# A change to a kernel

A Trainium2 kernel in Tile for eight cores. Each change is traced through the code before it is run; then its result is given, and at the end why.

## The inputs

From the reference program:

~~~python
kernel_name = 'mk_decoder_postln_d1_seqx_r4_1db7b8'
~~~

The reference program's inputs, by name, type and shape, before any split over the cores:

~~~text
x: bfloat16 [8, 512, 256]
ctx_1024: bfloat16 [8, 512, 256]
L0_attn_Wq: bfloat16 [256, 256]
L0_attn_Wkv: bfloat16 [256, 512]
L0_attn_q_g: bfloat16 [16]
L0_attn_q_b: bfloat16 [16]
L0_attn_k_g: bfloat16 [16]
L0_attn_k_b: bfloat16 [16]
L0_attn_Wwin: bfloat16 [256, 32]
L0_attn_bwin: bfloat16 [32]
L0_attn_Wout: bfloat16 [256, 256]
L0_ffn_router_w: bfloat16 [8, 256]
L0_ffn_expert_w1: bfloat16 [8, 1024, 256]
L0_ffn_expert_w2: bfloat16 [8, 256, 1024]
~~~

## The kernel

This version passes the check below.

~~~python
import concourse.bass as bass
import concourse.tile as tile
from concourse import mybir
from concourse.libnrt import PhysicalAddress, get_dma_mask_from_physical, logical_to_physical_core_id
F32 = mybir.dt.float32
BF = mybir.dt.bfloat16
AF = mybir.ActivationFunctionType
OP = mybir.AluOpType
AX = mybir.AxisListType
CORES = ("core_a", "core_b", "hbm")
NW = 17
KB = 48
EPS = 1e-5
def input_shard_spec():
    return {"x": (CORES, None, None), "ctx_1024": (CORES, None, None)}
def kernel(tc, ins, outs):
    nc = tc.nc
    ins = {k: (v[:] if len(v.shape) == 1 else v[:, :] if len(v.shape) == 2 else v[:, :, :]) for k, v in ins.items()}
    x = ins["x"].flatten_outer_dims()
    ctx = ins["ctx_1024"].flatten_outer_dims()
    out = outs[0][:, :, :]
    V, S, G, T, SY = nc.vector, nc.scalar, nc.gpsimd, nc.tensor, nc.sync
    with tc.sbuf_pool(name="cst", bufs=1) as C, \
         tc.sbuf_pool(name="wk", bufs=2) as W, \
         tc.psum_pool(name="ps", bufs=7) as PS, \
         tc.psum_pool(name="po", bufs=1) as PO, \
         tc.tile_pool(name="dr", bufs=1, space=bass.MemoryType.DRAM) as DR:
        def ps(shape=(128, 512), dt=F32):
            t = PS.tile([128, 512] if dt == F32 else [128, 1024], dt, tag="ps", name="ps")
            return t
        xT = C.tile([128, 2, 512], BF, name="xT")
        SY.dma_start(out=xT[:], in_=x[:, :], transpose=True)
        wwin = C.tile([128, 2, 32], BF, name="wwin")
        S.dma_start(out=wwin[:], in_=ins["L0_attn_Wwin"].rearrange("(k p) n -> p k n", p=128))
        wkv = C.tile([128, 2, 512], BF, name="wkv")
        S.dma_start(out=wkv[:], in_=ins["L0_attn_Wkv"].rearrange("(k p) n -> p k n", p=128))
        wq = C.tile([128, 2, 256], BF, name="wq")
        SY.dma_start(out=wq[:], in_=ins["L0_attn_Wq"].rearrange("(k p) n -> p k n", p=128))
        bwin = C.tile([1, 32], BF, name="bwin")
        SY.dma_start(out=bwin[:], in_=ins["L0_attn_bwin"].unsqueeze(0))
        gb4 = C.tile([16, 4], BF, name="gb4")
        with nc.allow_non_contiguous_dma(reason="four 16-vectors"):
            for i, nm in enumerate(["k_g", "k_b", "q_g", "q_b"]):
                SY.dma_start(out=gb4[:, i:i + 1], in_=ins["L0_attn_" + nm].unsqueeze(1))
        ident = C.tile([128, 128], BF, name="ident")
        V.memset(ident[:], 1.0)
        G.affine_select(ident[:], ident[:], pattern=[[-1, 128]], compare_op=OP.is_equal, fill=0.0, base=0, channel_multiplier=1)
        bm = C.tile([128, 8, 16], BF, name="bm")
        V.memset(bm[:], 1.0 / 16)
        G.affine_select(bm[:], bm[:], pattern=[[-16, 8], [0, 16]], compare_op=OP.is_ge, fill=0.0, base=0, channel_multiplier=1)
        G.affine_select(bm[:], bm[:], pattern=[[16, 8], [0, 16]], compare_op=OP.is_ge, fill=0.0, base=15, channel_multiplier=-1)
        bmf = bm[:].rearrange("p a b -> p (a b)")
        cm = C.tile([128, 128], BF, name="cm")
        V.tensor_sub(cm[:], ident[:], bmf)
        hm = C.tile([128, 4], F32, name="hm")
        V.tensor_add(hm[:], bm[:, 0:4, 0], bm[:, 4:8, 0])
        V.tensor_scalar(hm[:], hm[:], 16.0, None, OP.mult)
        rep = C.tile([16, 8, 16], BF, name="rep")
        V.tensor_copy(rep[:], ident[0:16, 0:16].unsqueeze(1).broadcast_to([16, 8, 16]))
        ones = C.tile([128, 128], BF, name="ones")
        V.memset(ones[:], 1.0)
        epsc = C.tile([128, 1], F32, name="epsc")
        V.memset(epsc[:], EPS)
        nhalf = C.tile([128, 1], F32, name="nhalf")
        V.memset(nhalf[:], -0.5)
        rr = C.tile([128, 9], F32, name="rr")
        G.iota(rr[:], pattern=[[1, 9]], base=0, channel_multiplier=0, allow_small_or_imprecise_dtypes=True)
        zr = C.tile([8, 16, 17], BF, name="zr")
        V.memset(zr[:], 0.0)
        V.memset(zr[:, :, 16], 1.0)
        km = C.tile([128, 2, 4, 528], BF, name="km")
        V.memset(km[:, :, :, 0:8], 0.0)
        V.memset(km[:, :, :, 520:528], 0.0)
        vs = C.tile([128, 4, 16, 17], BF, name="vs")
        V.memset(vs[:, :, :, 16], 1.0)
        every = C.tile([128, 8, 4, 256], BF, name="every")
        spare = every[:].rearrange("p r t n -> p (r t n)")[:, 16 * 272:]
        neg = spare[:, 1152:1920]
        V.memset(neg, -1e9)
        vbf = C.tile([128, 16 * 272], BF, name="vb")
        vb = vbf[:].rearrange("p (a b c d) -> p a b c d", a=16, b=8, c=2)
        V.memset(vbf[:].bitcast(F32), 0.0)
        eb = C.tile([128, 2, 16, 64], BF, name="eb")
        V.memset(eb[:].rearrange("p a b c -> p (a b c)").bitcast(F32), 0.0)
        pw = ps()
        for t in range(4):
            for k in range(2):
                T.matmul(pw[:, t * 32:(t + 1) * 32], xT[:, k, t * 128:(t + 1) * 128], wwin[:, k, :], start=(k == 0), stop=False)
            T.matmul(pw[:, t * 32:(t + 1) * 32], ones[0:1, :], bwin[:], start=False, stop=True)
        wp = C.tile([128, 4, 32], F32, name="wp")
        S.activation(wp[:], pw[:, 0:128].rearrange("p (t n) -> p t n", t=4), AF.Silu)
        th = C.tile([128, 4, 32], F32, name="th")
        S.activation(th[:], wp[:], AF.Tanh, scale=0.5)
        wid = C.tile([128, 4, 16], F32, name="wid")
        V.tensor_scalar(wid[:], th[:, :, 0:16], 4.0, 4.5, OP.mult, OP.add)
        shp = C.tile([128, 4, 16], F32, name="shp")
        V.tensor_scalar(shp[:], th[:, :, 16:32], 4.75, 5.25, OP.mult, OP.add)
        z = spare[:, 0:1152].bitcast(F32).rearrange("p (t w h) -> p t w h", t=4, w=9)
        V.tensor_tensor(z, wid[:].unsqueeze(2).broadcast_to([128, 4, 9, 16]),
                        rr[:].unsqueeze(1).unsqueeze(3).broadcast_to([128, 4, 9, 16]), OP.subtract)
        V.tensor_tensor(z, z, shp[:].unsqueeze(2).broadcast_to([128, 4, 9, 16]), OP.mult)
        S.activation(z, z, AF.Tanh, scale=0.5)
        pen = C.tile([128, 4, NW, 16], BF, name="pen")
        V.tensor_scalar(pen[:, :, 8:17], z, -1.0, 5000.0, OP.add, OP.mult)
        G.tensor_copy(pen[:, :, 0:8], pen[:, :, 16:8:-1])
        sil = []
        for i, wt in enumerate((wkv, wq)):
            for c in range(2):
                p = ps()
                for k in range(2):
                    T.matmul(p[:], wt[:, k, c * 128: (c + 1) * 128], xT[:, k, :], start=(k == 0), stop=(k == 1))
                s_ = W.tile([128, 512], BF, tag="silu", name="silu", bufs=4)
                S.activation(s_[:], p[:], AF.Silu)
                sil.append((i, c, s_))
        for t in range(0, 4, 2):
            p = ps()
            for j in range(2):
                for k in range(2):
                    T.matmul(p[:, j * 256:(j + 1) * 256], xT[:, k, (t + j) * 128:(t + j + 1) * 128], wkv[:, k, 256:512], start=(k == 0), stop=(k == 1))
            for j in range(2):
                S.activation(vs[:, t + j, :, 0:16], p[:, j * 256:(j + 1) * 256].rearrange("p (h d) -> p h d", h=16), AF.Silu)
        gbf = C.tile([128, 4], F32, name="gbf")
        pg = ps()
        T.matmul(pg[:, 0:4], rep[:].rearrange("p a b -> p (a b)"), gb4[:], start=True, stop=True)
        V.tensor_scalar(gbf[:, 2:4], pg[:, 2:4], 0.25, None, OP.mult)
        V.tensor_copy(gbf[:, 0:2], pg[:, 0:2])
        pd = DR.tile([512, KB * 16], BF, name="pd")
        vd = DR.tile([528, 272], BF, name="vd")
        for t in range(4):
            G.dma_start(out=pd[t * 128:(t + 1) * 128, :], in_=neg)
        G.dma_start(out=vd[0:8, :], in_=zr[:].rearrange("p h d -> p (h d)"))
        G.dma_start(out=vd[520:528, :], in_=zr[:].rearrange("p h d -> p (h d)"))
        pb = C.tile([128, 4, KB, 16], BF, name="pb")
        for t in range(4):
            dst = bass.AP(pd.tensor, pd.offset + t * 128 * KB * 16, [[32 * KB * 16, 4], [(KB + 1) * 16, 32], [1, NW * 16]])
            G.dma_start(out=dst, in_=pen[:, t].rearrange("p w h -> p (w h)"))
        G.dma_start(out=vd[8:520, :].rearrange("(t p) n -> p t n", p=128), in_=vs[:].rearrange("p t h d -> p t (h d)"))
        for t in range(0, 4, 2):
            SY.dma_start(out=pb[:, t:t + 2].rearrange("p t k h -> p t (k h)"), in_=pd[t * 128:(t + 2) * 128, :].rearrange("(t p) n -> p t n", p=128))
        vr = every[:].rearrange("p r t n -> p (r t n)")[:, 0:16 * 272].rearrange("p (b h d) -> p b h d", b=16, h=16)
        for o in (0, 64):
            vsrc = bass.AP(vd.tensor, vd.offset, [[272, KB], [32 * 272, 16], [1, 272]])
            SY.dma_start(out=vr[o:o + KB].rearrange("p b h d -> p b (h d)"), in_=vsrc)
        for u in range(2):
            for i, o in enumerate((0, 64)):
                G.tensor_copy(vb[o:o + KB, 8 * u:8 * u + 8, :, i, :], vr[o:o + KB, 8 * u:8 * u + 8, i::2, :])
        qn = C.tile([128, 2, 512], BF, name="qn")
        lnt = W.tile([128, 2, 8, 256], BF, tag="P8", name="P8", bufs=1)
        lns = lnt[:].rearrange("p a b c -> p (a b c)").bitcast(F32).rearrange("p (n s) -> p n s", n=4)
        pcs = []
        for n, (i, c, s_) in enumerate(sil):
            pc = ps()
            T.matmul(pc[:], cm[:], s_[:], start=True, stop=True)
            sq = W.tile([128, 512], BF, tag="sq", name="sq")
            if n % 2:
                S.activation(sq[:], pc[:], AF.Square)
            else:
                V.tensor_copy(sq[:], pc[:])
                V.tensor_tensor(sq[:], sq[:], sq[:], OP.mult)
            pv = ps()
            T.matmul(pv[:], bmf, sq[:], start=True, stop=True)
            S.activation(lns[:, n], pv[:], AF.Ln, bias=epsc[:])
            pcs.append(pc)
        hbuf = C.tile([128, 2, 8, 256], BF, name="hbuf")
        hb2 = hbuf[:].rearrange("p a b c -> p a (b c)")
        rs, tm = [hb2[:, i].rearrange("p (n s) -> p n s", n=4) for i in range(2)]
        for lo, hi in ((0, 288), (288, 512)):
            S.activation(rs[:, :, lo:hi], lns[:, :, lo:hi], AF.Exp, scale=-0.5)
            for n in (0, 2, 1, 3):
                i, c = n // 2, n % 2
                V.scalar_tensor_tensor(tm[:, n, lo:hi], pcs[n][:, lo:hi], gbf[:, 2 * i:2 * i + 1], rs[:, n, lo:hi], OP.mult, OP.mult)
                bcol = gbf[:, 2 * i + 1:2 * i + 2]
                if i == 1:
                    V.tensor_scalar(qn[:, c, lo:hi], tm[:, n, lo:hi], bcol, None, OP.add)
                else:
                    for v in range(4):
                        (G if v == 3 else V).tensor_scalar(km[:, c, v, 8 + lo:8 + hi], tm[:, n, lo:hi], bcol, hm[:, v:v + 1], OP.add, OP.mult)
        ctxT = C.tile([128, 2, 512], BF, name="ctxT")
        SY.dma_start(out=ctxT[:], in_=ctx[:, :], transpose=True)
        xtok = C.tile([128, 4, 256], BF, name="xtok")
        SY.dma_start(out=xtok[:], in_=x.rearrange("(t p) n -> p t n", p=128))
        ctok = C.tile([128, 4, 256], BF, name="ctok")
        SY.dma_start(out=ctok[:], in_=ctx.rearrange("(t p) n -> p t n", p=128))
        wout = C.tile([128, 2, 256], BF, name="wout")
        SY.dma_start(out=wout[:], in_=ins["L0_attn_Wout"].rearrange("(k p) n -> p k n", p=128))
        rw8 = C.tile([8, 256], BF, name="rw8")
        SY.dma_start(out=rw8[:], in_=ins["L0_ffn_router_w"])
        w1T = C.tile([128, 8, 2, 1024], BF, name="w1T")
        w2T = C.tile([128, 8, 8, 256], BF, name="w2T")
        for e in range(8):
            for dst, nm in ((w1T, "w1"), (w2T, "w2")):
                d = SY.dma_start(out=dst[:, e], in_=ins["L0_ffn_expert_" + nm][e], transpose=True)
                if e:
                    tc.keep_in_program_order(d)
        cneg = C.tile([128, 128], BF, name="cneg")
        G.memset(cneg[:], 0.0)
        G.affine_select(cneg[:], cneg[:], pattern=[[-1, 128]], compare_op=OP.is_ge, fill=-1e10, base=0, channel_multiplier=1)
        rw = C.tile([128, 2, 8], F32, name="rw")
        prw = ps(dt=BF)
        for k in range(2):
            T.transpose(prw[:, k * 8:(k + 1) * 8], rw8[:, k * 128:(k + 1) * 128], ident[0:8, 0:8])
        V.tensor_copy(rw[:], prw[:, 0:16].rearrange("p (k e) -> p k e", k=2))
        identf = C.tile([128, 128], F32, name="identf")
        G.tensor_copy(identf[:], ident[:])
        tri = C.tile([128, 128], BF, name="tri")
        G.memset(tri[:], 1.0)
        G.affine_select(tri[:], tri[:], pattern=[[1, 128]], compare_op=OP.is_ge, fill=0.0, base=0, channel_multiplier=-1)
        io = C.tile([128, 256], BF, name="io")
        G.iota(io[:], pattern=[[1, 256]], base=1, channel_multiplier=0, allow_small_or_imprecise_dtypes=True)
        tw = C.tile([128, 4, 8, 2], BF, name="tw")
        for j in range(2):
            G.iota(tw[:, j::2, :, 0], pattern=[[0, 2], [0, 8]], base=128 * j + 1, channel_multiplier=1, allow_small_or_imprecise_dtypes=True)
        Mk = C.tile([128, 4, 8], BF, name="Mk")
        x2h = C.tile([128, 4, 256], BF, name="x2h")
        x2l = C.tile([128, 4, 256], BF, name="x2l")
        ybuf = C.tile([128, 2, 2, 256], BF, name="ybuf")
        yT = C.tile([128, 2, 2, 256], BF, name="yT")
        G.memset(yT[:].rearrange("p a b c -> p (a b c)").bitcast(F32), 0.0)
        G.memset(hbuf[:].rearrange("p a b c -> p (a b c)").bitcast(F32), 0.0)
        G.memset(ybuf[:].rearrange("p a b c -> p (a b c)").bitcast(F32), 0.0)
        mine = C.tile([128, 4, 256], BF, name="mine")
        def ln_stats(src):
            st = W.tile([128, 6], F32, tag="bst", name="bst", bufs=4)
            mv = W.tile([128, 2], F32, tag="bmv", name="bmv", bufs=4)
            V.bn_stats(st[:], src)
            V.bn_aggr(mv[:], st[:])
            r = W.tile([128, 1], F32, tag="r2", name="r2", bufs=4)
            G.tensor_scalar(r[:], mv[:, 1:2], EPS, None, OP.add)
            G.tensor_tensor(r[:], r[:], nhalf[:], OP.pow)
            return mv, r
        def norm(dst, src, mv, r, eng=V):
            eng.tensor_scalar(dst, src, mv[:, 0:1], r[:], OP.subtract, OP.mult)
        def transpose2(dst, src, dt=BF):
            p = ps(dt=dt)
            for k in range(2):
                T.transpose(p[:, k * 128:(k + 1) * 128], src[:, k * 128:(k + 1) * 128], (ident if dt == BF else identf)[:])
            S.activation(dst, p[:, 0:256].rearrange("p (k n) -> p k n", k=2), AF.Copy)
        def attn(t):
            E = eb[:, t % 2].rearrange("p (c g j) k -> p g c j k", c=2, g=2)
            pbt = pb[:, t].rearrange("p k (c g j) -> p g c j k", c=2, g=2)
            mx = W.tile([128, 2, 8], BF, tag="mx", name="mx", bufs=4)
            scs = []
            for g in range(2):
                sc = ps()
                scs.append(sc)
                T.matmul(sc[:, 0:384].rearrange("p (c j k) -> p c j k", c=2, j=4), ident[:], pbt[:, g], start=True, stop=True)
                for c in range(2):
                    for b in range(4):
                        o = t * 128 + b * 32
                        T.matmul(sc[b * 32:(b + 1) * 32, c * 192:(c + 1) * 192].rearrange("p (j k) -> p j k", j=4),
                                 qn[64 * g:64 * g + 64, c, o:o + 32], km[64 * g:64 * g + 64, c, :, o:o + KB],
                                 start=False, stop=True, skip_group_check=True)
            for g in range(2):
                s3 = scs[g][:, 0:384].rearrange("p (h k) -> p h k", k=KB)
                V.tensor_reduce(mx[:, g], s3, AX.X, OP.max, negate=True)
                T.matmul(scs[g][:, 0:384], ident[:], mx[:, g].unsqueeze(2).broadcast_to([128, 8, KB]),
                         start=False, stop=True, skip_group_check=True)
                for c in range(2):
                    S.activation(E[:, g, c, :, 0:KB], scs[g][:, c * 192:(c + 1) * 192].rearrange("p (j k) -> p j k", j=4), AF.Exp)
                yield
            E = eb[:, t % 2]
            pt = ps(dt=BF)
            at = W.tile([128, 8, 128], BF, tag="at", name="at", bufs=3)
            for u in range(2):
                for j in range(4 * u, 4 * u + 4):
                    T.transpose(pt[:, j * 128:(j + 1) * 128], E[:, 2 * j:2 * j + 2, :].rearrange("p a k -> p (a k)"), ident[:])
            S.activation(at[:, 0:4], pt[:, 0:512].rearrange("p (j n) -> p j n", j=4), AF.Copy)
            V.tensor_copy(at[:, 4:8], pt[:, 512:1024].rearrange("p (j n) -> p j n", j=4))
            yield
            po = ps()
            for j in range(8):
                for b in range(4):
                    T.matmul(po[b * 32:(b + 1) * 32, j * 34:(j + 1) * 34], at[:, j, b * 32:(b + 1) * 32],
                             vb[:, 4 * t + b, j].rearrange("p a d -> p (a d)"), start=True, stop=True)
            yield
            po3 = po[:, 0:272].rearrange("p (h d) -> p h d", d=17)
            ri = W.tile([128, 16], F32, tag="ri", name="ri", bufs=4)
            V.reciprocal(ri[:], po3[:, :, 16])
            ob = W.tile([128, 16, 16], BF, tag="ob", name="ob", bufs=4)
            V.tensor_tensor(ob[:], po3[:, :, 0:16], ri[:].unsqueeze(2).broadcast_to([128, 16, 16]), OP.mult)
            yield
            oT = W.tile([128, 2, 128], BF, tag="oT", name="oT", bufs=4)
            transpose2(oT[:], ob[:].rearrange("p h d -> p (h d)"))
            pz = ps()
            for c in range(2):
                T.matmul(pz[:, 0:256], oT[:, c, :], wout[:, c, :], start=(c == 0), stop=(c == 1))
            yield
            tz = W.tile([128, 256], F32, tag="tz", name="tz", bufs=2)
            S.activation(tz, pz[:, 0:256], AF.Tanh, scale=0.5)
            V.scalar_tensor_tensor(tz, tz, 1.0, pz[:, 0:256], OP.add, OP.mult)
            y1 = W.tile([128, 256], F32, tag="y1", name="y1", bufs=2)
            V.scalar_tensor_tensor(y1[:], tz, 0.5, xtok[:, t, :], OP.mult, OP.add)
            yield
            mv, r = ln_stats(y1[:])
            x1 = W.tile([128, 256], F32, tag="x1", name="x1", bufs=4)
            x1b = W.tile([128, 256], BF, tag="x1b", name="x1b", bufs=4)
            x1T = W.tile([128, 2, 128], BF, tag="x1T", name="x1T", bufs=4)
            yield
            norm(x1b[:], y1[:], mv, r)
            transpose2(x1T[:], x1b[:])
            norm(x1[:], y1[:], mv, r, G)
            yield
            n = (t + 1) * 128
            pq = ps()
            for k in range(2):
                T.matmul(pq[:, 0:n], x1T[:, k, :], ctxT[:, k, 0:n], start=(k == 0), stop=False)
            T.matmul(pq[:, n - 128:n], ident[:], cneg[:], start=False, stop=True)
            ss = W.tile([128, 1], F32, tag="ss", name="ss", bufs=4)
            m = W.tile([128, 1], F32, tag="m", name="m", bufs=4)
            V.tensor_reduce(m[:], pq[:, 0:n], AX.X, OP.max, negate=True)
            V.tensor_scalar(m[:], m[:], 1.0 / 16, None, OP.mult)
            yield
            P = W.tile([128, 512], BF, tag="P", name="P", bufs=3)
            S.activation(P[:, 0:n], pq[:, 0:n], AF.Exp, bias=m[:], scale=1.0 / 16, accum_out=ss[:])
            yield
            pt = ps(dt=BF)
            for i in range(t + 1):
                T.transpose(pt[:, i * 128:(i + 1) * 128], P[:, i * 128:(i + 1) * 128], ident[:])
            PT = W.tile([128, 512], BF, tag="PT", name="PT", bufs=2)
            S.activation(PT[:, 0:n], pt[:, 0:n], AF.Copy)
            pa = ps()
            for i in range(t + 1):
                T.matmul(pa[:, 0:256], PT[:, i * 128:(i + 1) * 128], ctok[:, i, :], start=(i == 0), stop=(i == t))
            yield
            y2 = W.tile([128, 256], F32, tag="y2", name="y2", bufs=2)
            V.reciprocal(ss[:], ss[:])
            V.scalar_tensor_tensor(y2[:], pa[:, 0:256], ss[:], x1[:], OP.mult, OP.add)
            yield
            mv, r = ln_stats(y2[:])
            x2 = W.tile([128, 256], F32, tag="x2", name="x2", bufs=3)
            x2T = W.tile([128, 2, 128], F32, tag="x2T", name="x2T", bufs=2)
            yield
            norm(x2[:], y2[:], mv, r)
            transpose2(x2T[:], x2[:], F32)
            norm(x2h[:, t], y2[:], mv, r, G)
            G.tensor_tensor(x2l[:, t], x2[:], x2h[:, t], OP.subtract)
            yield
            pr_ = ps()
            for k in range(2):
                T.matmul(pr_[:, 0:8], x2T[:, k, :], rw[:, k, :], start=(k == 0), stop=(k == 1))
            rs_ = W.tile([128, 8], F32, tag="rs_", name="rs_", bufs=4)
            V.tensor_copy(rs_[:], pr_[:, 0:8])
            m8 = W.tile([128, 8], F32, tag="m8", name="m8", bufs=4)
            V.max(m8[:], rs_[:])
            V.tensor_scalar(Mk[:, t], rs_[:], m8[:, 1:2], None, OP.is_ge)
            dd = W.tile([128, 1], F32, tag="dd", name="dd", bufs=4)
            V.tensor_sub(dd[:], m8[:, 1:2], m8[:, 0:1])
            S.activation(dd[:], dd[:], AF.Tanh, scale=0.5)
            yield
            e1 = W.tile([128, 8], F32, tag="e1", name="e1", bufs=4)
            V.tensor_scalar(e1[:], rs_[:], m8[:, 0:1], None, OP.is_equal)
            wb = W.tile([128, 1], F32, tag="wb", name="wb", bufs=4)
            V.tensor_scalar(wb[:], dd[:], 0.5, 0.5, OP.mult, OP.add)
            V.tensor_scalar(e1[:], e1[:], dd[:], None, OP.mult)
            V.scalar_tensor_tensor(tw[:, t, :, 1], Mk[:, t], wb[:], e1[:], OP.mult, OP.subtract)
            yield
        I32 = mybir.dt.int32
        ET = mybir.EngineType
        def experts(h):
            t0 = 2 * h
            pr = ps()
            for j in range(2):
                T.matmul(pr[0:1, 16:24], ones[:, 0:1], Mk[:, t0 + j], start=(j == 0), stop=(j == 1))
            for j in range(2):
                T.matmul(pr[:, j * 8:(j + 1) * 8], tri[:], Mk[:, t0 + j], start=True, stop=(j == 0))
                if j:
                    T.matmul(pr[:, 8:16], ones[:], Mk[:, t0], start=False, stop=True)
            cf = W.tile([1, 16], F32, tag="cf", name="cf")
            V.tensor_scalar(cf[:, 8:16], pr[0:1, 16:24], 128.0, 127.0, OP.is_gt, OP.mult)
            ci = W.tile([1, 16], I32, tag="ci", name="ci")
            V.tensor_scalar(ci[:, 0:8], pr[0:1, 16:24], 1.0, None, OP.max)
            V.tensor_scalar(ci[:, 8:16], cf[:, 8:16], 1.0, None, OP.add)
            R = W.tile([128, 2, 8], F32, tag="R", name="R")
            V.tensor_tensor(R[:], pr[:, 0:16].rearrange("p (t e) -> p t e", t=2), Mk[:, t0:t0 + 2], OP.mult)
            _, cnt = nc.values_load_multi_w_load_instructions(ci[:, :], engines=(ET.PE, ET.Activation, ET.DVE), min_val=1, max_val=256,
                                                              skip_runtime_bounds_check_because="the counts are clamped to 1..256")
            for e in range(0, 8, 4):
                T.move_shape([T.shape_register(16 * h + e + i) for i in range(4)], [[(1, cnt[e + i])] for i in range(4)])
                V.move_shape([V.shape_register(8 * h + e + i) for i in range(4)], [[(1, cnt[e + i]), (256, 2)] for i in range(4)])
                S.move_shape([S.shape_register(16 * h + e + i) for i in range(4)], [[(1, cnt[e + i]), (256, 2)] for i in range(4)])
            for e in range(0, 8, 4):
                T.move_shape([T.shape_register(16 * h + 8 + e + i) for i in range(4)], [[(1, cnt[8 + e + i])] for i in range(4)])
                S.move_shape([S.shape_register(16 * h + 8 + e + i) for i in range(4)], [[(1, cnt[8 + e + i]), (128, 2)] for i in range(4)])
            yield
            P = W.tile([128, 2, 8, 256], BF, tag="P8", name="P8", bufs=1)
            pout = PO.tile([128, 512], F32, tag="po", name="po")
            p2 = pout[:].rearrange("p (t n) -> p t n", t=2)
            T.matmul(pout[:], ident[:], x2h[:, t0:t0 + 2].rearrange("p t n -> p (t n)"), start=True, stop=True)
            T.matmul(pout[:], ident[:], x2l[:, t0:t0 + 2].rearrange("p t n -> p (t n)"), start=False, stop=True, skip_group_check=True)
            xss, PTs = {}, {}
            def dispatch(e):
                rn = T.shape_register(16 * h + e)
                for j in range(2):
                    V.tensor_scalar(P[:, j, e, :], io[:], R[:, j, e:e + 1], None, OP.is_equal)
                px = ps()
                for k in range(2):
                    for j in range(2):
                        T.matmul(px[:, k * 256:(k + 1) * 256].shape_from_register(rn), x2h[:, t0 + j, k * 128:(k + 1) * 128],
                                 P[:, j, e, :].shape_from_register(rn), start=(j == 0), stop=(j == 1))
                xs = W.tile([128, 2, 256], BF, tag="xs", name="xs", bufs=3)
                rv = V.shape_register(8 * h + e)
                V.tensor_copy(xs[:].shape_from_register(rv), px[:].rearrange("p (k n) -> p k n", k=2).shape_from_register(rv))
                pi = ps()
                for c in range(2):
                    for j in range(2):
                        T.matmul(pi[:, 2 * c:2 * c + 2], P[:, j, e, c * 128:(c + 1) * 128], tw[:, t0 + j, e, :], start=(j == 0), stop=(j == 1))
                inf = W.tile([128, 4], F32, tag="inf", name="inf", bufs=3)
                V.tensor_copy(inf[:], pi[:, 0:4])
                PT = W.tile([128, 2, 256], BF, tag="PT8", name="PT8", bufs=4)
                for c in range(2):
                    (G if c else V).tensor_scalar(PT[:, c], io[:], inf[:, 2 * c:2 * c + 1], inf[:, 2 * c + 1:2 * c + 2], OP.is_equal, OP.mult)
                xss[e], PTs[e] = xs, PT
            def up(e):
                rn, ra, hb, xs = T.shape_register(16 * h + e), S.shape_register(16 * h + e), hbuf[:, e % 2], xss[e]
                for f in range(0, 8, 2):
                    p = ps()
                    for g in range(2):
                        for k in range(2):
                            T.matmul(p[:, g * 256:(g + 1) * 256].shape_from_register(rn), w1T[:, e, k, (f + g) * 128:(f + g + 1) * 128],
                                     xs[:, k, :].shape_from_register(rn), start=(k == 0), stop=(k == 1))
                    S.activation(hb[:, f:f + 2, :].shape_from_register(ra), p[:].rearrange("p (g n) -> p g n", g=2).shape_from_register(ra), AF.Gelu)
            def down(e):
                rn, ra, hb, yt = T.shape_register(16 * h + e), S.shape_register(16 * h + e), hbuf[:, e % 2], yT[:, e % 2]
                py = ps()
                for k in range(2):
                    for f in range(8):
                        T.matmul(py[:, k * 256:(k + 1) * 256].shape_from_register(rn), w2T[:, e, f, k * 128:(k + 1) * 128],
                                 hb[:, f, :].shape_from_register(rn), start=(f == 0), stop=(f == 7))
                S.activation(yt[:].shape_from_register(ra), py[:].rearrange("p (k n) -> p k n", k=2).shape_from_register(ra), AF.Copy)
            def turn(e):
                rt, rc, rv, yt, yb = (T.shape_register(16 * h + 8 + e), S.shape_register(16 * h + 8 + e),
                                      V.shape_register(8 * h + e), yT[:, e % 2], ybuf[:, e % 2])
                py = ps(dt=BF)
                for k in range(2):
                    T.transpose(py[:, k * 128:(k + 1) * 128], yt[:, k, 0:128], ident[:])
                V.tensor_copy(yb[:, 0], py[:, 0:256])
                py = ps(dt=F32)
                T.matmul(py[:, 0:128].shape_from_register(rt), yt[:, 0, 128:256], ident[:].shape_from_register(rt), start=True, stop=True)
                T.matmul(py[:, 128:256].shape_from_register(rt), yt[:, 1, 128:256], ident[:].shape_from_register(rt), start=True, stop=True)
                S.activation(yb[:, 1].rearrange("p (k n) -> p k n", k=2).shape_from_register(rc),
                             py[:, 0:256].rearrange("p (k n) -> p k n", k=2).shape_from_register(rc), AF.Copy)
            def combine(e):
                rc, yb, PT = T.shape_register(16 * h + 8 + e), ybuf[:, e % 2], PTs[e]
                for j in range(2):
                    T.matmul(p2[:, j], PT[:, 0, j * 128:(j + 1) * 128], yb[:, 0], start=False, stop=True, skip_group_check=True)
                for j in range(2):
                    for k in range(2):
                        T.matmul(p2[:, j, k * 128:(k + 1) * 128].shape_from_register(rc), PT[:, 1, j * 128:(j + 1) * 128],
                                 yb[:, 1, k * 128:(k + 1) * 128].shape_from_register(rc), start=False, stop=True, skip_group_check=True)
            dispatch(0)
            yield
            dispatch(1)
            up(0)
            yield
            for e in range(8):
                if e + 2 < 8:
                    dispatch(e + 2)
                    yield
                if e + 1 < 8:
                    up(e + 1)
                    yield
                down(e)
                yield
                if e:
                    combine(e - 1)
                    yield
                turn(e)
                yield
            combine(7)
            for j in range(2):
                mv, r = ln_stats(p2[:, j])
                norm(mine[:, t0 + j, :], p2[:, j], mv, r)
            yield
        def run(gens):
            live = list(gens)
            while live:
                for g in list(live):
                    if next(g, "end") == "end":
                        live.remove(g)
        def delayed(g, n):
            for _ in range(n):
                yield
            yield from g
        ready = set()
        done = []
        def tile_(t):
            yield from attn(t)
            ready.add(t)
        def half(h):
            while not {2 * h, 2 * h + 1} <= ready:
                yield
            g = experts(h)
            next(g)
            while h and not done:
                yield
            yield from g
            done.append(h)
        run([delayed(tile_(t), 3 * t) for t in range(4)] + [half(0), half(1)])
        CH = [list(range(8))]
        pid = nc.partition_id(engines=[mybir.EngineType.SP, mybir.EngineType.Pool])
        with tc.collective(replica_groups=CH, shared_outs=[every[:]], sems=2) as cc:
            for h in range(2):
                inc = 0
                for arm in tc.SwitchCoreId([mybir.EngineType.Pool], n=128):
                    r = arm.logical % 8
                    dst = logical_to_physical_core_id(arm.logical - r, arm.node_id_4, trn_type="TRN2")
                    mask = get_dma_mask_from_physical(arm.pa.phys, dst)
                    to = PhysicalAddress.from_phys(dst)
                    cc.remote_dma(every[:, r, 2 * h:2 * h + 2], mine[:, 2 * h:2 * h + 2, :], remote_sem=cc.sems[h],
                                  pid=to.pnc, routing_id=to.rid, dma_engine_mask=mask)
                    inc += bin(mask).count("1") if arm.logical < 8 else 0
                with tc.If(pid == 0):
                    cc.wait_inc(cc.sems[h], inc, acquire=[every[:, :, 2 * h:2 * h + 2]])
                    for t in (2 * h, 2 * h + 1):
                        SY.dma_start(out=out.rearrange("r (t p) n -> p r t n", p=128)[:, :, t], in_=every[:, :, t, :])
~~~

## The check

Each version is built for the chip and then run in the instruction-level simulator with its race detector on. The run must end, and the outputs must be finite and agree with the reference within bounds. A version can fail by a data race, a semaphore race, a deadlock, NaN or inf, wrong values, a read of memory that it has not written, or a refusal by the build. The simulator fills memory that was never written with NaN and refuses most reads of bytes that still belong to an earlier tile. Tile gives a tile its slot at its first write; tiles of one tag take their slots in the order in which the code first writes them, while other ready work may be reordered; a deadlock over slots is found when the kernel is built. The race detector takes semaphore waits and drains, with what follows from them, as order. Queue order serves between TensorE's matmuls and transposes, except in the row-tile case below; on another engine it does not order a compute instruction's write after an earlier compute instruction's read, whatever the distance. It also counts as data races, when nothing orders them, two engines on one PSUM bank and 32-partition quadrant, reads included; two matmuls from different row tiles of one tiling mode into one bank and quadrant; and two Pool instructions in which different Q7 cores both read or both write the same 16 partitions, the cores being counted from each operand's start partition. A wait on an engine's compute instruction covers its earlier compute instructions. Most reads of SBUF or PSUM bytes last written under another tensor's name are refused, padding included.

## Change 1, to the kernel above

~~~diff
--- before.py
+++ after.py
@@ -30,14 +30,14 @@
             return t
         xT = C.tile([128, 2, 512], BF, name="xT")
         SY.dma_start(out=xT[:], in_=x[:, :], transpose=True)
+        wkv = C.tile([128, 2, 512], BF, name="wkv")
+        S.dma_start(out=wkv[:], in_=ins["L0_attn_Wkv"].rearrange("(k p) n -> p k n", p=128))
         wwin = C.tile([128, 2, 32], BF, name="wwin")
         S.dma_start(out=wwin[:], in_=ins["L0_attn_Wwin"].rearrange("(k p) n -> p k n", p=128))
-        wkv = C.tile([128, 2, 512], BF, name="wkv")
-        S.dma_start(out=wkv[:], in_=ins["L0_attn_Wkv"].rearrange("(k p) n -> p k n", p=128))
+        bwin = C.tile([1, 32], BF, name="bwin")
+        S.dma_start(out=bwin[:], in_=ins["L0_attn_bwin"].unsqueeze(0))
         wq = C.tile([128, 2, 256], BF, name="wq")
         SY.dma_start(out=wq[:], in_=ins["L0_attn_Wq"].rearrange("(k p) n -> p k n", p=128))
-        bwin = C.tile([1, 32], BF, name="bwin")
-        SY.dma_start(out=bwin[:], in_=ins["L0_attn_bwin"].unsqueeze(0))
         gb4 = C.tile([16, 4], BF, name="gb4")
         with nc.allow_non_contiguous_dma(reason="four 16-vectors"):
             for i, nm in enumerate(["k_g", "k_b", "q_g", "q_b"]):
@@ -45,6 +45,14 @@
         ident = C.tile([128, 128], BF, name="ident")
         V.memset(ident[:], 1.0)
         G.affine_select(ident[:], ident[:], pattern=[[-1, 128]], compare_op=OP.is_equal, fill=0.0, base=0, channel_multiplier=1)
+        every = C.tile([128, 8, 4, 256], BF, name="every")
+        flat = every[:].rearrange("p r t n -> p (r t n)")
+        vr = flat[:, 0:2176].rearrange("p (b n) -> p b n", b=16)
+        z = flat[:, 2176:3328].bitcast(F32).rearrange("p (t w h) -> p t w h", t=4, w=9)
+        neg = flat[:, 3328:4096]
+        lnc = flat[:, 4096:5120].bitcast(F32)
+        rsc = flat[:, 5120:5632]
+        V.memset(neg, -1e9)
         bm = C.tile([128, 8, 16], BF, name="bm")
         V.memset(bm[:], 1.0 / 16)
         G.affine_select(bm[:], bm[:], pattern=[[-16, 8], [0, 16]], compare_op=OP.is_ge, fill=0.0, base=0, channel_multiplier=1)
@@ -52,11 +60,6 @@
         bmf = bm[:].rearrange("p a b -> p (a b)")
         cm = C.tile([128, 128], BF, name="cm")
         V.tensor_sub(cm[:], ident[:], bmf)
-        hm = C.tile([128, 4], F32, name="hm")
-        V.tensor_add(hm[:], bm[:, 0:4, 0], bm[:, 4:8, 0])
-        V.tensor_scalar(hm[:], hm[:], 16.0, None, OP.mult)
-        rep = C.tile([16, 8, 16], BF, name="rep")
-        V.tensor_copy(rep[:], ident[0:16, 0:16].unsqueeze(1).broadcast_to([16, 8, 16]))
         ones = C.tile([128, 128], BF, name="ones")
         V.memset(ones[:], 1.0)
         epsc = C.tile([128, 1], F32, name="epsc")
@@ -65,23 +68,45 @@
         V.memset(nhalf[:], -0.5)
         rr = C.tile([128, 9], F32, name="rr")
         G.iota(rr[:], pattern=[[1, 9]], base=0, channel_multiplier=0, allow_small_or_imprecise_dtypes=True)
+        bmc = C.tile([128, 32], BF, name="bmc")
+        V.memset(bmc[:], 0.0)
+        V.tensor_copy(bmc[:, 0:8], bm[:, :, 0])
+        ex = C.tile([128, 8, 16], BF, name="ex")
+        for n in range(4):
+            V.tensor_copy(ex[32 * n:32 * n + 32], ident[32 * n:32 * n + 32, 32 * n:32 * n + 8].unsqueeze(2).broadcast_to([32, 8, 16]))
+        exf = ex[:].rearrange("p a b -> p (a b)")
+        hm = C.tile([128, 2], F32, name="hm")
+        V.tensor_reduce(hm[:], bm[:, :, 0].rearrange("p (j v) -> p v j", v=2), AX.X, OP.add)
+        V.tensor_scalar(hm[:], hm[:], 16.0, None, OP.mult)
+        rep = C.tile([16, 8, 16], BF, name="rep")
+        V.tensor_copy(rep[:], ident[0:16, 0:16].unsqueeze(1).broadcast_to([16, 8, 16]))
         zr = C.tile([8, 16, 17], BF, name="zr")
         V.memset(zr[:], 0.0)
         V.memset(zr[:, :, 16], 1.0)
-        km = C.tile([128, 2, 4, 528], BF, name="km")
+        km = C.tile([128, 2, 2, 528], BF, name="km")
         V.memset(km[:, :, :, 0:8], 0.0)
         V.memset(km[:, :, :, 520:528], 0.0)
-        vs = C.tile([128, 4, 16, 17], BF, name="vs")
-        V.memset(vs[:, :, :, 16], 1.0)
-        every = C.tile([128, 8, 4, 256], BF, name="every")
-        spare = every[:].rearrange("p r t n -> p (r t n)")[:, 16 * 272:]
-        neg = spare[:, 1152:1920]
-        V.memset(neg, -1e9)
-        vbf = C.tile([128, 16 * 272], BF, name="vb")
-        vb = vbf[:].rearrange("p (a b c d) -> p a b c d", a=16, b=8, c=2)
-        V.memset(vbf[:].bitcast(F32), 0.0)
+        vs = C.tile([128, 4, 2, 8, 17], BF, name="vs")
+        V.memset(vs[:, :, :, :, 16], 1.0)
         eb = C.tile([128, 2, 16, 64], BF, name="eb")
         V.memset(eb[:].rearrange("p a b c -> p (a b c)").bitcast(F32), 0.0)
+        pd = DR.tile([512, KB * 16], BF, name="pd")
+        vd = DR.tile([528, 272], BF, name="vd")
+        for t in range(4):
+            G.dma_start(out=pd[t * 128:(t + 1) * 128, :], in_=neg)
+        G.dma_start(out=vd[0:8, :], in_=zr[:].rearrange("p h d -> p (h d)"))
+        G.dma_start(out=vd[520:528, :], in_=zr[:].rearrange("p h d -> p (h d)"))
+        sil = []
+        def project(i, c):
+            wt = (wkv, wq)[i]
+            p = ps()
+            for k in range(2):
+                T.matmul(p[:], wt[:, k, c * 128: (c + 1) * 128], xT[:, k, :], start=(k == 0), stop=(k == 1))
+            s_ = W.tile([128, 512], BF, tag="silu", name="silu", bufs=4)
+            S.activation(s_[:], p[:], AF.Silu)
+            sil.append(s_)
+        project(0, 0)
+        project(0, 1)
         pw = ps()
         for t in range(4):
             for k in range(2):
@@ -95,86 +120,80 @@
         V.tensor_scalar(wid[:], th[:, :, 0:16], 4.0, 4.5, OP.mult, OP.add)
         shp = C.tile([128, 4, 16], F32, name="shp")
         V.tensor_scalar(shp[:], th[:, :, 16:32], 4.75, 5.25, OP.mult, OP.add)
-        z = spare[:, 0:1152].bitcast(F32).rearrange("p (t w h) -> p t w h", t=4, w=9)
-        V.tensor_tensor(z, wid[:].unsqueeze(2).broadcast_to([128, 4, 9, 16]),
-                        rr[:].unsqueeze(1).unsqueeze(3).broadcast_to([128, 4, 9, 16]), OP.subtract)
-        V.tensor_tensor(z, z, shp[:].unsqueeze(2).broadcast_to([128, 4, 9, 16]), OP.mult)
-        S.activation(z, z, AF.Tanh, scale=0.5)
+        project(1, 0)
+        project(1, 1)
         pen = C.tile([128, 4, NW, 16], BF, name="pen")
-        V.tensor_scalar(pen[:, :, 8:17], z, -1.0, 5000.0, OP.add, OP.mult)
-        G.tensor_copy(pen[:, :, 0:8], pen[:, :, 16:8:-1])
-        sil = []
-        for i, wt in enumerate((wkv, wq)):
-            for c in range(2):
-                p = ps()
-                for k in range(2):
-                    T.matmul(p[:], wt[:, k, c * 128: (c + 1) * 128], xT[:, k, :], start=(k == 0), stop=(k == 1))
-                s_ = W.tile([128, 512], BF, tag="silu", name="silu", bufs=4)
-                S.activation(s_[:], p[:], AF.Silu)
-                sil.append((i, c, s_))
+        pb = C.tile([128, 4, KB, 16], BF, name="pb")
+        for t in (0, 2):
+            zt = z[:, t:t + 2]
+            V.tensor_tensor(zt, wid[:, t:t + 2].unsqueeze(2).broadcast_to([128, 2, 9, 16]),
+                            rr[:].unsqueeze(1).unsqueeze(3).broadcast_to([128, 2, 9, 16]), OP.subtract)
+            V.tensor_tensor(zt, zt, shp[:, t:t + 2].unsqueeze(2).broadcast_to([128, 2, 9, 16]), OP.mult)
+            S.activation(zt, zt, AF.Tanh, scale=0.5)
+            V.tensor_scalar(pen[:, t:t + 2, 8:17], zt, -1.0, 5000.0, OP.add, OP.mult)
+            G.tensor_copy(pen[:, t:t + 2, 0:8], pen[:, t:t + 2, 16:8:-1])
+            for u in (t, t + 1):
+                dst = bass.AP(pd.tensor, pd.offset + u * 128 * KB * 16, [[32 * KB * 16, 4], [(KB + 1) * 16, 32], [1, NW * 16]])
+                SY.dma_start(out=dst, in_=pen[:, u].rearrange("p w h -> p (w h)"))
         for t in range(0, 4, 2):
             p = ps()
             for j in range(2):
                 for k in range(2):
                     T.matmul(p[:, j * 256:(j + 1) * 256], xT[:, k, (t + j) * 128:(t + j + 1) * 128], wkv[:, k, 256:512], start=(k == 0), stop=(k == 1))
             for j in range(2):
-                S.activation(vs[:, t + j, :, 0:16], p[:, j * 256:(j + 1) * 256].rearrange("p (h d) -> p h d", h=16), AF.Silu)
+                S.activation(vs[:, t + j, :, :, 0:16].rearrange("p i j d -> p j i d"),
+                             p[:, j * 256:(j + 1) * 256].rearrange("p (j i d) -> p j i d", j=8, i=2), AF.Silu)
+        SY.dma_start(out=vd[8:520, :].rearrange("(t p) n -> p t n", p=128), in_=vs[:].rearrange("p t i j d -> p t (i j d)"))
+        for t in range(0, 4, 2):
+            SY.dma_start(out=pb[:, t:t + 2].rearrange("p t k h -> p t (k h)"), in_=pd[t * 128:(t + 2) * 128, :].rearrange("(t p) n -> p t n", p=128))
+            if t == 0:
+                for i in range(2):
+                    vsrc = bass.AP(vd.tensor, vd.offset + 136 * i, [[272, KB], [32 * 272, 16], [1, 136]])
+                    SY.dma_start(out=vr[64 * i:64 * i + KB], in_=vsrc)
         gbf = C.tile([128, 4], F32, name="gbf")
         pg = ps()
         T.matmul(pg[:, 0:4], rep[:].rearrange("p a b -> p (a b)"), gb4[:], start=True, stop=True)
         V.tensor_scalar(gbf[:, 2:4], pg[:, 2:4], 0.25, None, OP.mult)
         V.tensor_copy(gbf[:, 0:2], pg[:, 0:2])
-        pd = DR.tile([512, KB * 16], BF, name="pd")
-        vd = DR.tile([528, 272], BF, name="vd")
-        for t in range(4):
-            G.dma_start(out=pd[t * 128:(t + 1) * 128, :], in_=neg)
-        G.dma_start(out=vd[0:8, :], in_=zr[:].rearrange("p h d -> p (h d)"))
-        G.dma_start(out=vd[520:528, :], in_=zr[:].rearrange("p h d -> p (h d)"))
-        pb = C.tile([128, 4, KB, 16], BF, name="pb")
-        for t in range(4):
-            dst = bass.AP(pd.tensor, pd.offset + t * 128 * KB * 16, [[32 * KB * 16, 4], [(KB + 1) * 16, 32], [1, NW * 16]])
-            G.dma_start(out=dst, in_=pen[:, t].rearrange("p w h -> p (w h)"))
-        G.dma_start(out=vd[8:520, :].rearrange("(t p) n -> p t n", p=128), in_=vs[:].rearrange("p t h d -> p t (h d)"))
-        for t in range(0, 4, 2):
-            SY.dma_start(out=pb[:, t:t + 2].rearrange("p t k h -> p t (k h)"), in_=pd[t * 128:(t + 2) * 128, :].rearrange("(t p) n -> p t n", p=128))
-        vr = every[:].rearrange("p r t n -> p (r t n)")[:, 0:16 * 272].rearrange("p (b h d) -> p b h d", b=16, h=16)
-        for o in (0, 64):
-            vsrc = bass.AP(vd.tensor, vd.offset, [[272, KB], [32 * 272, 16], [1, 272]])
-            SY.dma_start(out=vr[o:o + KB].rearrange("p b h d -> p b (h d)"), in_=vsrc)
-        for u in range(2):
-            for i, o in enumerate((0, 64)):
-                G.tensor_copy(vb[o:o + KB, 8 * u:8 * u + 8, :, i, :], vr[o:o + KB, 8 * u:8 * u + 8, i::2, :])
+        bh = C.tile([128, 2], F32, name="bh")
+        V.tensor_scalar(bh[:], hm[:], gbf[:, 1:2], None, OP.mult)
         qn = C.tile([128, 2, 512], BF, name="qn")
-        lnt = W.tile([128, 2, 8, 256], BF, tag="P8", name="P8", bufs=1)
-        lns = lnt[:].rearrange("p a b c -> p (a b c)").bitcast(F32).rearrange("p (n s) -> p n s", n=4)
-        pcs = []
-        for n, (i, c, s_) in enumerate(sil):
-            pc = ps()
-            T.matmul(pc[:], cm[:], s_[:], start=True, stop=True)
-            sq = W.tile([128, 512], BF, tag="sq", name="sq")
-            if n % 2:
-                S.activation(sq[:], pc[:], AF.Square)
-            else:
-                V.tensor_copy(sq[:], pc[:])
-                V.tensor_tensor(sq[:], sq[:], sq[:], OP.mult)
-            pv = ps()
-            T.matmul(pv[:], bmf, sq[:], start=True, stop=True)
-            S.activation(lns[:, n], pv[:], AF.Ln, bias=epsc[:])
-            pcs.append(pc)
         hbuf = C.tile([128, 2, 8, 256], BF, name="hbuf")
         hb2 = hbuf[:].rearrange("p a b c -> p a (b c)")
-        rs, tm = [hb2[:, i].rearrange("p (n s) -> p n s", n=4) for i in range(2)]
-        for lo, hi in ((0, 288), (288, 512)):
-            S.activation(rs[:, :, lo:hi], lns[:, :, lo:hi], AF.Exp, scale=-0.5)
-            for n in (0, 2, 1, 3):
-                i, c = n // 2, n % 2
-                V.scalar_tensor_tensor(tm[:, n, lo:hi], pcs[n][:, lo:hi], gbf[:, 2 * i:2 * i + 1], rs[:, n, lo:hi], OP.mult, OP.mult)
-                bcol = gbf[:, 2 * i + 1:2 * i + 2]
-                if i == 1:
-                    V.tensor_scalar(qn[:, c, lo:hi], tm[:, n, lo:hi], bcol, None, OP.add)
-                else:
-                    for v in range(4):
-                        (G if v == 3 else V).tensor_scalar(km[:, c, v, 8 + lo:8 + hi], tm[:, n, lo:hi], bcol, hm[:, v:v + 1], OP.add, OP.mult)
+        cen, tm = [hb2[:, i].rearrange("p (n s) -> p n s", n=4) for i in range(2)]
+        pcs = []
+        for n in range(4):
+            pc = ps()
+            T.matmul(pc[:], cm[:], sil[n][:], start=True, stop=True)
+            pcs.append(pc)
+        sqs = []
+        for n in range(4):
+            if n % 2 == 0:
+                V.tensor_copy(cen[:, n], pcs[n][:])
+            else:
+                S.activation(cen[:, n], pcs[n][:], AF.Copy)
+            sq = W.tile([128, 512], BF, tag="sq", name="sq", bufs=4)
+            V.tensor_tensor(sq[:], cen[:, n], cen[:, n], OP.mult)
+            sqs.append(sq)
+        pv = ps()
+        for n in range(4):
+            T.matmul(pv[32 * n:32 * n + 32, :], bmc[:], sqs[n][:], start=True, stop=True)
+        S.activation(lnc, pv[:], AF.Ln, bias=epsc[:])
+        def ranged(lo, hi):
+            w = hi - lo
+            S.activation(rsc[:, lo:hi], lnc[:, lo:hi], AF.Exp, scale=-0.5)
+            for c in range(2):
+                pr = ps()
+                for i in range(2):
+                    n = 2 * i + c
+                    T.matmul(pr[:, i * w:(i + 1) * w], exf[32 * n:32 * n + 32, :], rsc[32 * n:32 * n + 32, lo:hi], start=True, stop=True)
+                for i in range(2):
+                    n = 2 * i + c
+                    V.scalar_tensor_tensor(tm[:, n, lo:hi], pr[:, i * w:(i + 1) * w], gbf[:, 2 * i:2 * i + 1], cen[:, n, lo:hi], OP.mult, OP.mult)
+                V.tensor_scalar(km[:, c, 0, 8 + lo:8 + hi], tm[:, c, lo:hi], gbf[:, 1:2], hm[:, 0:1], OP.add, OP.mult)
+                S.activation(km[:, c, 1, 8 + lo:8 + hi], tm[:, c, lo:hi], AF.Identity, bias=bh[:, 1:2], scale=hm[:, 1:2])
+                V.tensor_scalar(qn[:, c, lo:hi], tm[:, 2 + c, lo:hi], gbf[:, 3:4], None, OP.add)
+        ranged(0, 144)
         ctxT = C.tile([128, 2, 512], BF, name="ctxT")
         SY.dma_start(out=ctxT[:], in_=ctx[:, :], transpose=True)
         xtok = C.tile([128, 4, 256], BF, name="xtok")
@@ -190,8 +209,7 @@
         for e in range(8):
             for dst, nm in ((w1T, "w1"), (w2T, "w2")):
                 d = SY.dma_start(out=dst[:, e], in_=ins["L0_ffn_expert_" + nm][e], transpose=True)
-                if e:
-                    tc.keep_in_program_order(d)
+                tc.keep_in_program_order(d)
         cneg = C.tile([128, 128], BF, name="cneg")
         G.memset(cneg[:], 0.0)
         G.affine_select(cneg[:], cneg[:], pattern=[[-1, 128]], compare_op=OP.is_ge, fill=-1e10, base=0, channel_multiplier=1)
@@ -246,10 +264,11 @@
                 T.matmul(sc[:, 0:384].rearrange("p (c j k) -> p c j k", c=2, j=4), ident[:], pbt[:, g], start=True, stop=True)
                 for c in range(2):
                     for b in range(4):
-                        o = t * 128 + b * 32
-                        T.matmul(sc[b * 32:(b + 1) * 32, c * 192:(c + 1) * 192].rearrange("p (j k) -> p j k", j=4),
-                                 qn[64 * g:64 * g + 64, c, o:o + 32], km[64 * g:64 * g + 64, c, :, o:o + KB],
-                                 start=False, stop=True, skip_group_check=True)
+                        for rw_ in range(2):
+                            o, q0 = t * 128 + b * 32, 64 * g + 32 * rw_
+                            T.matmul(sc[b * 32:(b + 1) * 32, c * 192 + rw_ * 96:c * 192 + rw_ * 96 + 96].rearrange("p (j k) -> p j k", j=2),
+                                     qn[q0:q0 + 32, c, o:o + 32], km[q0:q0 + 32, c, :, o:o + KB],
+                                     start=False, stop=True, skip_group_check=True)
             for g in range(2):
                 s3 = scs[g][:, 0:384].rearrange("p (h k) -> p h k", k=KB)
                 V.tensor_reduce(mx[:, g], s3, AX.X, OP.max, negate=True)
@@ -269,9 +288,10 @@
             yield
             po = ps()
             for j in range(8):
-                for b in range(4):
-                    T.matmul(po[b * 32:(b + 1) * 32, j * 34:(j + 1) * 34], at[:, j, b * 32:(b + 1) * 32],
-                             vb[:, 4 * t + b, j].rearrange("p a d -> p (a d)"), start=True, stop=True)
+                for i in range(2):
+                    for b in range(4):
+                        T.matmul(po[b * 32:(b + 1) * 32, (2 * j + i) * 17:(2 * j + i + 1) * 17], at[64 * i:64 * i + KB, j, b * 32:(b + 1) * 32],
+                                 vr[64 * i:64 * i + KB, 4 * t + b, j * 17:(j + 1) * 17], start=True, stop=True)
             yield
             po3 = po[:, 0:272].rearrange("p (h d) -> p h d", d=17)
             ri = W.tile([128, 16], F32, tag="ri", name="ri", bufs=4)
@@ -495,7 +515,11 @@
                 yield
             yield from g
             done.append(h)
-        run([delayed(tile_(t), 3 * t) for t in range(4)] + [half(0), half(1)])
+        def ranges():
+            for lo, hi in ((144, 328), (328, 512)):
+                ranged(lo, hi)
+                yield
+        run([tile_(0), ranges()] + [delayed(tile_(t), 3 * t) for t in range(1, 4)] + [half(0), half(1)])
         CH = [list(range(8))]
         pid = nc.partition_id(engines=[mybir.EngineType.SP, mybir.EngineType.Pool])
         with tc.collective(replica_groups=CH, shared_outs=[every[:]], sems=2) as cc:
~~~

### Trace

1. Hunks in order.
- Loads: `wkv` moves first and `bwin` moves to the S queue.
- `every` is allocated early and carved into `vr` [0:2176], `z` [2176:3328], `neg` [3328:4096], `lnc` [4096:5120] and `rsc` [5120:5632].
- New tiles `bmc` [128,32] and `ex` [128,8,16]. `hm` shrinks to two columns, `km` to two variants, `vs` becomes [128,4,2,8,17], and `vb` goes.
- `pd`/`vd` fills move earlier. `project()` replaces the silu loop. The penalty is built two tiles at a time, and its DMAs move from G to SY.
- Layer norm: `lnt` goes. `cen` and `tm` are the two halves of `hbuf`, `pv` is one bank of four quadrants, and `ranged(lo, hi)` uses a PSUM tile `pr`.
- Expert weights: e = 0 also keeps program order.
- Scores: an inner loop over `rw_` gives 32-row operands. PV: an inner loop over `i` gives 48-row operands.
- `ranges()` runs (144,328) and (328,512) inside `run`.

2. Do the carved regions overlap? `vr` is 16*136 = 2176 elements. `z` is 4*9*16 = 576 fp32 = 1152 bf16 elements. `neg` is 48*16 = 768. `lnc` is 512 fp32 = 1024 elements, and `rsc` is 512. The last end, 5632, is below 8192. They are disjoint, and all are views under the name `every`.

3. Does the V path read unwritten rows? `vr[64 * i:64 * i + KB]` is filled from offset `136 * i`, rows 0..47 and 64..111. PV reads `at[64 * i:64 * i + KB` against `vr[64 * i:64 * i + KB, 4 * t + b, j * 17:(j + 1) * 17]`, so rows 48..63 are not touched. Head 2j+i sits at (i, j, d) in `vs`, and the output column is `(2 * j + i) * 17`. The indexing agrees.

4. Does the new mask arithmetic hold? `hm` sums 1/16 over j for parity v and multiplies by 16, giving one for heads of that parity. Score rows `q0 = 64 * g + 32 * rw_` hold heads 4g+2rw_ and the next one; the columns `c * 192 + rw_ * 96` plus v*48 land at the right head. `ex` has `ident[32n+q, 32n+a]`, one at q = a. `pv` rows with q of 8 or more are sums over zero columns, so Ln sees EPS and stays finite. These are right.

5. `pv[32 * n:32 * n + 32, :]` with `bmc[:]`: K = 128, M = 32, four column tiles in four quadrants of one bank. All have the full row extent, so there are no different row tiles here.

6. `ranged(0, 144)`, w = 144, c = 0. The lines are `T.matmul(pr[:, i * w:(i + 1) * w], exf[32 * n:32 * n + 32, :], rsc[32 * n:32 * n + 32, lo:hi], ...)`.
- i = 0: n = 0, stationary rows 0..31, output 128 partitions, columns 0..143 of bank `pr`.
- i = 1: n = 2, rows 64..95, output the same 128 partitions, columns 144..287 of the same bank.

Both have K = 32 and M = 128, so it is the same tiling mode with row tiles at 0 and 64. Is there any wait between them? Both inputs, `rsc` and `exf`, were complete before i = 0 could run; i = 1 depends on nothing that follows i = 0, and the V reader comes after both. The Trainium skill, on PSUM, says that different row tiles cannot access one PSUM bank at the same time and that software must synchronise them; measured, such a pair into one bank and quadrant raises the collision error, or gives silently wrong sums at small widths. Tile leaves two TensorE instructions in queue order only, which does not serve across row tiles. All four quadrants are shared. For c = 1 the pair is n = 1 (rows 32..63) and n = 3 (rows 96..127): the same conflict. This is a race.

7. Scores. Tile 0, g = 0, c = 0, b = 0: `rw_` 0 uses rows 0..31, columns 0..95 of `sc[0:32]`; `rw_` 1 uses rows 32..63, columns 96..191 of the same quadrant and bank. Both are 32x32 tiles, with no wait between. The old code had one 64-row tile per bank: g = 0 and g = 1 went to separate `ps()` tiles. The new one mixes two row tiles in a bank: a second race. The last trip, t = 3, g = 1, b = 3, has rows 64..95 and 96..127 into quadrant 3, the same again.

8. PV. j = 0: i = 0, b = 0 is a 48-row operand at row 0 writing `po[0:32, 0:17]`; i = 1, b = 0 starts at row 64 and writes `po[0:32, 17:34]`. Each fits a 64-row tile, so the row tiles differ, and the bank and quadrant are the same. The three column tiles between them add no wait: a third race.

9. `hbuf` lifetime. `cen` is `hb2[:, 0]`. The code order is: writes to `cen`, `ranged(0, 144)`, then the untouched `G.memset(hbuf[:].rearrange("p a b c -> p (a b c)").bitcast(F32), 0.0)`, and only in `run` do `ranged(144, 328)` and `ranged(328, 512)` read `cen[:, n, lo:hi]`. Tile orders these by trace order, so the later ranges read zeros. `tm` becomes 0 there, and `km` and `qn` for tokens 144..511 reduce to their biases. The values are finite and wrong. This shows only when outputs are compared.

10. Do the later ranges at least precede their readers in trace order? Tile 0 reads `km` columns to 143, within 8..151. Tile 1 starts after three delays, tile 2 after six; `ranges()` emits its two ranges in the first two rounds. The order holds.

11. Could the build stop first? PSUM use is short-lived: four `pcs`, one `pv`, then `pr` pairs, with seven slots in write order and no reader of these needing a later `ps` tile, so no slot cycle shows. Operand starts are 0, 32, 64 and 96. `bias=bh[:, 1:2]` and `scale=hm[:, 1:2]` are per-partition fp32 SBUF columns. `scalar_tensor_tensor` has one PSUM tensor and one SBUF tensor. `silu` has four slots for four tiles, and `sq` four for four. Nothing is refused on the printed lines.

12. Weighing. Two faults stand: the row-tile conflicts, in every `ranged` call, score tile and PV tile, with no wait on any schedule; and the zeroed `cen`. The first occurs in `ranged(0, 144)`, during execution, while the second would show only at the final comparison. The forecast is a data race on the PSUM bank of `pr`, repeated in `sc` and `po`, with wrong values behind it.

Verdict before the run: it fails with a data race (chance of passing: 2 in 100).

### Result

The version failed with a data race.

~~~text
concourse.bass_interp.WorkerRaceCondition: Worker process crashed during simulation: 1 (exit code 1), 2 (exit code 1), 3 (exit code 1), 4 (exit code 1), 5 (exit code 1), 6 (exit code 1), 7 (exit code 1), 8 (exit code 1)
Worker 1 raised bass_rust.PsumBankConflict: PSUM bank conflict (core 0): PE WRITE(ps_285) and the earlier PE WRITE(ps_285) both use PSUM bank 1, partitions 0-31, and nothing orders them: the earlier instruction is PE instruction #76 and engine PE is only synchronized with PE instructions through #74. PSUM collision: two Tensor Engine matmuls from different row tiles (stationary operands at SBUF partitions 0 and 64, tiling mode 32x128) write the same PSUM bank quadrant (partitions 0-127 and 0-127) without ordering. The PE array runs different row tiles of one tiling mode concurrently; on trn2 t [cut]
Prior Instruction I-286 :  PE Matmult wait:S[Activation_88]>=16 out=[dt.float32@ps_285_set:[[512, 128], [1, 144]]] in=[dt.bfloat16@every_126_set+5120:[[8192, 32], [1, 144]], dt.bfloat16@ex_145_set:[[128, 32], [1, 128]]] start_tensor_calc=True stop_tensor_calc=True tile_size=(32, 128) tile_position=(0, 0) ldweights=False  layer=timed_kernel
Current Instruction I-287 :  PE Matmult out=[dt.float32@ps_285_set+144:[[512, 128], [1, 144]]] in=[dt.bfloat16@every_126_set+529408:[[8192, 32], [1, 144]], dt.bfloat16@ex_145_set+8192:[[128, 32], [1, 128]]] start_tensor_calc=True stop_tensor_calc=True tile_size=(32, 128) tile_position=(64, 0) ldweights=False  update:S[PE_88]+=2 layer=timed_kernel
Prior Instruction Traceback:
File "kernel.py", line 196, in kernel
ranged(0, 144)
File "kernel.py", line 189, in ranged
T.matmul(pr[:, i * w:(i + 1) * w], exf[32 * n:32 * n + 32, :], rsc[32 * n:32 * n + 32, lo:hi], start=True, stop=True)
~~~

## Trying a fix

Step 6 found it: instructions I-286 and I-287 write `ps_285` from row tiles 0 and 64, mode 32x128; the message's end is cut. Each row tile needs its own bank, also in steps 7 and 8; step 9's `hbuf` memset must follow the last `ranged`.

~~~diff
--- before.py
+++ after.py
@@ -184,11 +184,9 @@
             S.activation(rsc[:, lo:hi], lnc[:, lo:hi], AF.Exp, scale=-0.5)
             for c in range(2):
-                pr = ps()
                 for i in range(2):
                     n = 2 * i + c
-                    T.matmul(pr[:, i * w:(i + 1) * w], exf[32 * n:32 * n + 32, :], rsc[32 * n:32 * n + 32, lo:hi], start=True, stop=True)
-                for i in range(2):
-                    n = 2 * i + c
-                    V.scalar_tensor_tensor(tm[:, n, lo:hi], pr[:, i * w:(i + 1) * w], gbf[:, 2 * i:2 * i + 1], cen[:, n, lo:hi], OP.mult, OP.mult)
+                    pr = ps()
+                    T.matmul(pr[:, 0:w], exf[32 * n:32 * n + 32, :], rsc[32 * n:32 * n + 32, lo:hi], start=True, stop=True)
+                    V.scalar_tensor_tensor(tm[:, n, lo:hi], pr[:, 0:w], gbf[:, 2 * i:2 * i + 1], cen[:, n, lo:hi], OP.mult, OP.mult)
                 V.tensor_scalar(km[:, c, 0, 8 + lo:8 + hi], tm[:, c, lo:hi], gbf[:, 1:2], hm[:, 0:1], OP.add, OP.mult)
                 S.activation(km[:, c, 1, 8 + lo:8 + hi], tm[:, c, lo:hi], AF.Identity, bias=bh[:, 1:2], scale=hm[:, 1:2])
@@ -235,5 +233,4 @@
         yT = C.tile([128, 2, 2, 256], BF, name="yT")
         G.memset(yT[:].rearrange("p a b c -> p (a b c)").bitcast(F32), 0.0)
-        G.memset(hbuf[:].rearrange("p a b c -> p (a b c)").bitcast(F32), 0.0)
         G.memset(ybuf[:].rearrange("p a b c -> p (a b c)").bitcast(F32), 0.0)
         mine = C.tile([128, 4, 256], BF, name="mine")
@@ -257,25 +254,28 @@
             E = eb[:, t % 2].rearrange("p (c g j) k -> p g c j k", c=2, g=2)
             pbt = pb[:, t].rearrange("p k (c g j) -> p g c j k", c=2, g=2)
-            mx = W.tile([128, 2, 8], BF, tag="mx", name="mx", bufs=4)
+            mx = W.tile([128, 4, 4], BF, tag="mx", name="mx", bufs=4)
             scs = []
-            for g in range(2):
+            for q in range(4):
+                g, rw_, q0 = q // 2, q % 2, 32 * q
                 sc = ps()
                 scs.append(sc)
-                T.matmul(sc[:, 0:384].rearrange("p (c j k) -> p c j k", c=2, j=4), ident[:], pbt[:, g], start=True, stop=True)
+                T.matmul(sc[:, 0:192].rearrange("p (c j k) -> p c j k", c=2, j=2), ident[:],
+                         pbt[:, g, :, 2 * rw_:2 * rw_ + 2, :], start=True, stop=True)
                 for c in range(2):
                     for b in range(4):
-                        for rw_ in range(2):
-                            o, q0 = t * 128 + b * 32, 64 * g + 32 * rw_
-                            T.matmul(sc[b * 32:(b + 1) * 32, c * 192 + rw_ * 96:c * 192 + rw_ * 96 + 96].rearrange("p (j k) -> p j k", j=2),
-                                     qn[q0:q0 + 32, c, o:o + 32], km[q0:q0 + 32, c, :, o:o + KB],
-                                     start=False, stop=True, skip_group_check=True)
-            for g in range(2):
-                s3 = scs[g][:, 0:384].rearrange("p (h k) -> p h k", k=KB)
-                V.tensor_reduce(mx[:, g], s3, AX.X, OP.max, negate=True)
-                T.matmul(scs[g][:, 0:384], ident[:], mx[:, g].unsqueeze(2).broadcast_to([128, 8, KB]),
+                        o = t * 128 + b * 32
+                        T.matmul(sc[b * 32:(b + 1) * 32, c * 96:(c + 1) * 96].rearrange("p (j k) -> p j k", j=2),
+                                 qn[q0:q0 + 32, c, o:o + 32], km[q0:q0 + 32, c, :, o:o + KB],
+                                 start=False, stop=True, skip_group_check=True)
+            for q in range(4):
+                g, rw_ = q // 2, q % 2
+                s3 = scs[q][:, 0:192].rearrange("p (h k) -> p h k", k=KB)
+                V.tensor_reduce(mx[:, q], s3, AX.X, OP.max, negate=True)
+                T.matmul(scs[q][:, 0:192], ident[:], mx[:, q].unsqueeze(2).broadcast_to([128, 4, KB]),
                          start=False, stop=True, skip_group_check=True)
-                for c in range(2):
-                    S.activation(E[:, g, c, :, 0:KB], scs[g][:, c * 192:(c + 1) * 192].rearrange("p (j k) -> p j k", j=4), AF.Exp)
-                yield
+                S.activation(E[:, g, :, 2 * rw_:2 * rw_ + 2, 0:KB],
+                             scs[q][:, 0:192].rearrange("p (c j k) -> p c j k", c=2, j=2), AF.Exp)
+                if rw_:
+                    yield
             E = eb[:, t % 2]
             pt = ps(dt=BF)
@@ -287,16 +287,17 @@
             V.tensor_copy(at[:, 4:8], pt[:, 512:1024].rearrange("p (j n) -> p j n", j=4))
             yield
-            po = ps()
+            pos = [ps() for _ in range(2)]
             for j in range(8):
                 for i in range(2):
                     for b in range(4):
-                        T.matmul(po[b * 32:(b + 1) * 32, (2 * j + i) * 17:(2 * j + i + 1) * 17], at[64 * i:64 * i + KB, j, b * 32:(b + 1) * 32],
+                        T.matmul(pos[i][b * 32:(b + 1) * 32, j * 17:(j + 1) * 17], at[64 * i:64 * i + KB, j, b * 32:(b + 1) * 32],
                                  vr[64 * i:64 * i + KB, 4 * t + b, j * 17:(j + 1) * 17], start=True, stop=True)
             yield
-            po3 = po[:, 0:272].rearrange("p (h d) -> p h d", d=17)
             ri = W.tile([128, 16], F32, tag="ri", name="ri", bufs=4)
-            V.reciprocal(ri[:], po3[:, :, 16])
             ob = W.tile([128, 16, 16], BF, tag="ob", name="ob", bufs=4)
-            V.tensor_tensor(ob[:], po3[:, :, 0:16], ri[:].unsqueeze(2).broadcast_to([128, 16, 16]), OP.mult)
+            for i in range(2):
+                po3 = pos[i][:, 0:136].rearrange("p (j d) -> p j d", d=17)
+                V.reciprocal(ri[:, i::2], po3[:, :, 16])
+                V.tensor_tensor(ob[:, i::2, :], po3[:, :, 0:16], ri[:, i::2].unsqueeze(2).broadcast_to([128, 8, 16]), OP.mult)
             yield
             oT = W.tile([128, 2, 128], BF, tag="oT", name="oT", bufs=4)
@@ -520,4 +521,5 @@
                 ranged(lo, hi)
                 yield
+            G.memset(hbuf[:].rearrange("p a b c -> p (a b c)").bitcast(F32), 0.0)
         run([tile_(0), ranges()] + [delayed(tile_(t), 3 * t) for t in range(1, 4)] + [half(0), half(1)])
         CH = [list(range(8))]
~~~

Every live `ps` tile now takes writes from one row tile of a mode, so `pr`, the scores and PV no longer pair row tiles in a bank. The memset is traced after both later ranges and before `up` uses `hbuf`. Scores hold four of seven slots and PV two; their readers need no later `ps` tile, so a slot deadlock seems unlikely. The remaining risks are the four-dimensional Exp pattern, the bfloat16 centred values and a fault not yet reached. Chance of passing: 77 in 100.

The patched version passed the check.

The run confirms that all hunks together pass; none was tested alone, and the patched version was not run on a chip. The patch cures the row-tile conflicts and moves the zeroing past its readers. It gives up bank sharing: scores take four `ps` slots instead of two and four max reductions instead of two, and PV takes two slots. The `hbuf` memset could likely be dropped instead, since `cen` and `tm` together fill `hbuf`.

## Why change 1 failed

The rule is the Trainium skill's, on PSUM: different row tiles may not write one bank and quadrant at the same time, and software must order them; disjoint columns do not help. Before the change, variance and PV matmuls used all 128 rows, and each score bank took one 64-row tile. A chip would be harmed: the skill's measurement on trn2 is error 1004 from 4 fp32 columns per matmul upward, and these are far wider.

The trace in hindsight. The forecast was right. Step 6 decided it, naming the lines and the pair of operands that the message reports.

The failing run stopped before the races of steps 7 and 8 and the zeroed `cen` of step 9 could show, so no run tested them alone. The patched version keeps the 32-row score operands and gives each row tile its own bank, gives PV two tiles through `pos[i]`, and issues the `hbuf` memset after both later ranges.

To carry over. When a change cuts a matmul's contraction rows into 32- or 64-row pieces, check that pieces starting at different partitions do not write the same PSUM bank and quadrant without a wait, disjoint columns included.
